# A change to a kernel

A Trainium2 kernel in Tile. Each change is traced through the code before it is run; then its result is given, and at the end why.

## The inputs

From the reference program:

~~~python
kernel_name = 'mk_decoder_postln_d4_seqx_r8_d5ea24'
~~~

The reference program's inputs, by name, type and shape:

~~~text
x: float32 [32, 64, 128]
ctx_1024: float32 [32, 64, 128]
mask_1x1xSxS2_bk0: bool [1, 1, 64, 64]
mask_Bx1x1xS2_ik0: int32 [32, 1, 1, 64]
mask_1x1xSxS2_ik0: int32 [1, 1, 64, 64]
L0_attn_wq: float32 [128, 128]
L0_attn_bq: float32 [128]
L0_attn_wk: float32 [128, 128]
L0_attn_bk: float32 [128]
L0_attn_wv: float32 [128, 128]
L0_attn_bv: float32 [128]
L0_attn_wo: float32 [128, 128]
L0_attn_bo: float32 [128]
L0_xattn_Wq_c: float32 [128, 128]
L0_xattn_bq_c: float32 [128]
L0_xattn_Wk_s: float32 [128, 128]
L0_xattn_bk_s: float32 [128]
L0_xattn_Wv_s: float32 [128, 128]
L0_xattn_bv_s: float32 [128]
L0_xattn_Wq_s: float32 [128, 128]
L0_xattn_bq_s: float32 [128]
L0_xattn_Wk_c: float32 [128, 128]
L0_xattn_bk_c: float32 [128]
L0_xattn_Wv_c: float32 [128, 128]
L0_xattn_bv_c: float32 [128]
L0_xattn_Wg: float32 [128, 256]
L0_xattn_bg: float32 [128]
L0_ffn_wqkv: float32 [2, 128, 1536]
L0_ffn_q_scale: float32 [2, 64]
L0_ffn_k_scale: float32 [2, 64]
L0_ffn_wo: float32 [2, 512, 128]
L0_ffn_ln_g: float32 [2, 128]
L0_ffn_ln_b: float32 [2, 128]
L0_ffn_w1: float32 [2, 128, 682]
L0_ffn_b1: float32 [2, 682]
L0_ffn_w2: float32 [2, 341, 128]
L0_ffn_b2: float32 [2, 128]
L1_attn_wq: float32 [1024, 128]
L1_attn_w_kv_down: float32 [64, 128]
L1_attn_w_k_up: float32 [1024, 64]
L1_attn_w_v_up: float32 [1024, 64]
L1_attn_wo: float32 [128, 1024]
L1_xattn_Wq: float32 [128, 128]
L1_xattn_Wk: float32 [128, 128]
L1_xattn_Wv: float32 [128, 128]
L1_xattn_Wo: float32 [128, 128]
L1_xattn_bo: float32 [128]
L1_ffn_Wr: float32 [8, 128]
L1_ffn_br: float32 [8]
L1_ffn_W1: float32 [8, 512, 128]
L1_ffn_b1: float32 [8, 512]
L1_ffn_W2: float32 [8, 128, 512]
L1_ffn_b2: float32 [8, 128]
L2_attn_Wq: float32 [128, 128]
L2_attn_bq: float32 [128]
L2_attn_Wk: float32 [128, 128]
L2_attn_bk: float32 [128]
L2_attn_Wv: float32 [128, 128]
L2_attn_bv: float32 [128]
L2_attn_Wo: float32 [128, 128]
L2_attn_bo: float32 [128]
L2_xattn_Wq: float32 [128, 128]
L2_xattn_bq: float32 [128]
L2_xattn_Wk: float32 [128, 128]
L2_xattn_bk: float32 [128]
L2_xattn_Wv: float32 [128, 128]
L2_xattn_bv: float32 [128]
L2_xattn_Wo: float32 [128, 128]
L2_xattn_bo: float32 [128]
L2_ffn_gate_w: float32 [128, 8]
L2_ffn_gate_b: float32 [8]
L2_ffn_w1: float32 [8, 128, 512]
L2_ffn_b1: float32 [8, 512]
L2_ffn_w2: float32 [8, 512, 128]
L2_ffn_b2: float32 [8, 128]
L3_attn_Wq: float32 [128, 128]
L3_attn_bq: float32 [128]
L3_attn_Wk: float32 [128, 128]
L3_attn_bk: float32 [128]
L3_attn_Wv: float32 [128, 128]
L3_attn_bv: float32 [128]
L3_attn_Wo: float32 [128, 128]
L3_attn_bo: float32 [128]
L3_attn_token_positions: int32 [256]
L3_xattn_Wq: float32 [128, 128]
L3_xattn_bq: float32 [128]
L3_xattn_Wk: float32 [128, 128]
L3_xattn_bk: float32 [128]
L3_xattn_Wv: float32 [128, 128]
L3_xattn_bv: float32 [128]
L3_ffn_kernel: bfloat16 [128, 128]
L3_ffn_input_scale: float32 [1]
L3_ffn_kernel_scale: float32 [1]
L3_ffn_bias: bfloat16 [128]
~~~

## The kernel

This version passes the check below. Parts that the changes do not touch are left out, as marked.

~~~python
import math
from contextlib import ExitStack
import ml_dtypes
import numpy as np
import concourse.bass as bass
import concourse.tile as tile
from concourse import mybir
from concourse._compat import with_exitstack
F32 = mybir.dt.float32
BF16 = mybir.dt.bfloat16
I32 = mybir.dt.int32
U8 = mybir.dt.uint8
U32 = mybir.dt.uint32
AF = mybir.ActivationFunctionType
ALU = mybir.AluOpType
AX = mybir.AxisListType
P = 128
B, S, D = 32, 64, 128
NT = B * S
NBLK = 4
TB = NT // NBLK
BPB = B // NBLK
TPB = TB // P
# ... lines 24 to 34 left out
def _constants():
# ... lines 36 to 73 left out
    base = (half + f(0.4 * 64)) / f(1.4 * 64)
# ... lines 75 to 95 left out
        self.rows, self.n, self.at, self.pieces = rows, 0, {}, []
# ... lines 97 to 99 left out
        self.at[name] = (self.n, a.shape[1], a.shape[0])
# ... lines 101 to 107 left out
def _packs(i):
# ... lines 109 to 116 left out
    first = ("ident", "ident2", "causal", "head4", "r0")
    late = ("first", "base1", "base2", "less1", "last2", "token", "rank8", "tri")
# ... lines 119 to 188 left out
    at = {n: pk.at for n, pk in packs.items()}
# ... lines 190 to 215 left out
def bc(ap, axis, n):
    ap = ap.unsqueeze(axis)
    shape = list(ap.shape)
    shape[axis] = n
    return ap.to_broadcast(shape)
class Steps:
    def __init__(self):
        self.work, self.fixed = {}, []
    def at(self, step, place, f):
        self.work.setdefault((step, place), []).append(f)
# ... lines 226 to 236 left out
class Decoder:
    def __init__(self, ctx, tc, ins, at, out):
        self.tc, self.nc, self.ins, self.at, self.out = tc, tc.nc, ins, at, out
        pool = lambda name, **k: ctx.enter_context(tc.tile_pool(name=name, bufs=1, **k))
        self.keep, self.work = pool("keep"), None
# ... lines 242 to 250 left out
    def sb(self, shape, tag, bufs, dt=F32):
        return self.work.tile(shape, dt, tag=tag, name=tag, bufs=bufs)
    def q2(self, shape, name, dt=F32):
        return self.work.tile(shape, dt, tag="q2", name=name, bufs=self.NQ[0])
    def q4(self, shape, name, dt=F32):
        return self.work.tile(shape, dt, tag="q4", name=name, bufs=self.NQ[1])
    def const(self, shape, name, dt=F32, bufs=1):
        return self.keep.tile(shape, dt, tag=name, name=name, bufs=bufs)
    def once(self, shape, name, dt=F32):
# ... lines 260 to 268 left out
        tag, bufs = self.ROTATING.get(name, ("w_" + name, 1))
# ... lines 270 to 280 left out
    def tt(self, out, a, b, op, eng=None):
        (eng or self.nc.vector).tensor_tensor(out=out, in0=a, in1=b, op=op)
    def setup(self):
# ... lines 284 to 330 left out
        for n in range(2):
            v = self.const([P, BPB, 8, 2, 9], f"v8_{n}")
            self.set_ones(v, nc.gpsimd)
            self.v8.append(v)
    def set_ones(self, v, eng):
        first = eng.memset(v, 0.0)
        eng.memset(v[0:64, :, :, 0, 8:9], 1.0)
        eng.memset(v[64:128, :, :, 1, 8:9], 1.0)
        return first.ins
    def clear(self, sp, first):
# ... lines 341 to 346 left out
        def part(dst, o, n, m, d):
            v = dst[o : o + P * n * m, :].rearrange("(p n m) d -> p n m d", n=n, m=m)
            i = self.nc.sync.dma_start(v, bc(zero[0][:, 0:m, 0:d], 1, n))
            self.cleared.append(i.ins)
        sp.at(first, 7, start)
        parts = [(self.sorted_x, i * P * 15, 5, 3, XR) for i in range(9)]
        parts += [(self.chosen_x, 0, 5, 1, XR), (self.token_y[1], 0, 16, 1, D)]
        for i, p in enumerate(parts):
            sp.at(first + 1 + 2 * i, 7, lambda p=p: part(*p))
    def ready_for(self, function, behind):
        self.nc.scalar.activation(self.sb([P, 1], "unused", 2), behind, function, scale=0.0)
    def rstd(self, var, n):
        nc = self.nc
        r = self.sb([P, TPB], "rstd", 4)
        nc.gpsimd.tensor_scalar(r[:, :n], var, EPS, None, ALU.add)
        self.tt(r[:, :n], r[:, :n], self.nhalf[:, :n], ALU.pow, nc.gpsimd)
        return r
    def layernorm(self, z, last=False):
        nc = self.nc
        st = self.sb([P, TPB, 6], "bnst", 3)
        mv = self.sb([P, TPB, 2], "bnmv", 3)
        for t in range(TPB):
            nc.vector.bn_stats(st[:, t, :], z[:, t, :])
        for t in range(TPB):
            nc.vector.bn_aggr(mv[:, t, :], st[:, t, :])
        r = self.rstd(mv[:, :, 1], TPB)
        x = self.const([P, TPB, D], "x", bufs=6)
        for t in range(TPB):
            nc.vector.tensor_scalar(
                x[:, t, :], z[:, t, :], mv[:, t, 0:1], r[:, t : t + 1], ALU.subtract, ALU.mult
            )
        if last:
# ... lines 379 to 387 left out
    def residual(self, x, row):
        r = self.q2([P, TPB, D], "resid")
        self.tt(r, x, bc(row, 1, TPB), ALU.add, self.nc.gpsimd)
        return r
    def norm(self, blk, z, pool=True, number=False, part=(0, TPB)):
        self.normed(blk, z, self.moments(blk, z, number, part), pool, part)
    def moments(self, blk, z, number=False, part=(0, TPB)):
        nc = self.nc
        t0, n = part
        st = self.sb([P, TPB, 6], "bnst", 3)
        mv = self.sb([P, TPB, 2], "bnmv", 3)
        for t in range(n):
            nc.vector.bn_stats(st[:, t, :], z[:, t0 + t, :])
        for t in range(n):
            nc.vector.bn_aggr(mv[:, t, :], st[:, t, :])
        r = self.rstd(mv[:, 0:n, 1], n)
        if t0 == 0:
            full = self.xfull[blk] = self.const([P, TPB, XR], "x", bufs=5)
            self.xt[blk], self.xT[blk] = full[:, :, 0:D], None
            if number:
                nc.gpsimd.tensor_copy(
                    full.bitcast(I32)[:, :, D:], bc(self.tokens[:, blk * TPB : (blk + 1) * TPB], 2, XR - D)
                )
        return mv, r
    def normed(self, blk, z, moments, pool=True, part=(0, TPB)):
        nc = self.nc
        (t0, n), (mv, r) = part, moments
        x = self.xt[blk]
        half = n // 2 if pool == "both" else 0
        if half or pool is None or pool:
            eng = nc.gpsimd if pool and not half else nc.vector
            for t in range(half, n):
                eng.tensor_scalar(
                    x[:, t0 + t, :], z[:, t0 + t, :], mv[:, t, 0:1], r[:, t : t + 1], ALU.subtract, ALU.mult
                )
        if half or pool is False:
            nb = self.negated(moments, n)
            for t in range(half or n):
                nc.scalar.activation(
                    x[:, t0 + t, :], z[:, t0 + t, :], AF.Identity, bias=nb[:, t : t + 1], scale=r[:, t : t + 1]
                )
    def negated(self, moments, n):
        mv, r = moments
        nb = self.sb([P, TPB], "nb", 3)
        self.nc.vector.scalar_tensor_tensor(nb[:, 0:n], mv[:, 0:n, 0], -1.0, r[:, 0:n], ALU.mult, ALU.mult)
# ... lines 433 to 436 left out
    def turn_x(self, blk, part=(0, TPB)):
        t0, n = part
# ... lines 439 to 445 left out
        t0, n = part
# ... lines 447 to 454 left out
    def attn8_prep(self, blk, w, src, rope, scale, setup, quick):
# ... lines 456 to 463 left out
        def turned(wname, bname, x, tab, o):
# ... lines 465 to 503 left out
        def values(v):
            x = src(blk)
            p3 = self.ps8("G", "vps").rearrange("p (b h d) -> p b h d", h=8, d=8)
            wv = w["wv"].rearrange("p (h u d) -> p h u d", u=2, d=8)
            for b in range(BPB):
                for u in range(2):
                    self.mm(p3[64 * u : 64 * u + 64, b], x[:, b * S : (b + 1) * S], wv[:, :, u, :])
            for u in range(2):
                r = slice(64 * u, 64 * u + 64)
                nc.scalar.copy(v[r, :, :, u, 0:8], p3[r])
        return got, (k_part, q_part, v_part), keys, values
    def attn8_scores(self, blk, pp, gg, prep, mask):
        nc = self.nc
        qT, kx = prep["q"], prep["k"]
        ps = self.ps8("S", "s8")
        kind, m = mask[0], mask[0] and getattr(self, mask[1])
        for h in range(2):
# ... lines 521 to 523 left out
            if kind == "all":
                self.mm(o.rearrange("p (h k) -> p h k", k=S), self.identb, bc(m, 1, 8), True, False)
            elif kind == "batch":
                n = blk * 4 + 2 * pp
                self.mm(o4, self.identb, bc(m[:, n : n + 2, :], 2, 4), True, False)
            elif kind == "heads":
                o2 = o.rearrange("p (n c) -> p n c", n=2)
                self.mm(o2, self.ident2, bc(m[:, g * 256 : (g + 1) * 256], 1, 2), True, False)
                low = m[0:64, 1024 + g * 256 : 1024 + (g + 1) * 256].rearrange("p (h k) -> p h k", k=S)[:, 0:4:2, :]
                self.mm(o4[:, :, 0:4:2, :], self.ident2[0:64, :], bc(low, 1, 2), False, False)
        for i in range(2):
            for j in range(2):
                for h in range(2):
                    r = slice(64 * gg + 32 * h, 64 * gg + 32 * h + 32)
                    for b2 in range(2):
# ... lines 539 to 541 left out
                        self.mm(o, qT[r, t], kx[j][r, :, t], kind is None, kind is None or (i == 1 and j == 1))
        s3 = ps.rearrange("p (h k) -> p h k", k=S)
        mx = self.sb([P, 16], "mx8", 4)
        nc.vector.tensor_reduce(mx, s3, AX.X, ALU.max)
        pr = self.q4([P, 16, S], "p8")
        self.tt(pr, s3, bc(mx, 2, S), ALU.subtract)
        return pr
    def attn8_turn(self, pr):
        flat = pr.rearrange("p h k -> p (h k)")
        out = []
        for h in range(2):
# ... lines 553 to 556 left out
            o = self.q2([P, 4, P], "pT")
            self.nc.scalar.copy(o, ps)
            out.append(o)
        return out
    def attn8(self, sp, base, name, src=None, rope=None, scale=1.0, row=None, mask=(None, None), has_out=True, split=False, number=False, turned=None, ahead=None, held=False):
# ... lines 562 to 568 stand in the diff
            if has_out and "bv" in w:
                ps = self.ps8("G", "bvps")
                self.mm(ps[:, 0:D], w["bv"].to_broadcast([P, P]), w["wo"])
                setup["row"] = self.sb([P, D], "borow", 2)
                self.tt(setup["row"], ps[:, 0:D], row, ALU.add)
            if rope is None and "bq" in w:
                setup["bqs"] = self.sb([P, 1], "bqs", 2)
                nc.vector.tensor_scalar(setup["bqs"], w["bq"], scale, None, ALU.mult)
        def prepare(blk, i):
            if i == 0 and blk not in prep:
                prep[blk] = self.attn8_prep(blk, setup["w"], src, rope, scale, setup, quick and blk == 0)
            prep[blk][1][i]()
        def early(blk, i):
            n = BPB * 8 * 2 * 9
            at = blk * (n + TB)
            if i == 0:
                prep[blk] = self.attn8_prep(blk, self.w[name], src, None, scale, setup, False)
                v = prep[blk][0]["v"] = self.big[:, at : at + n].rearrange("p (b h u d) -> p b h u d", h=8, u=2, d=9)
                self.after(self.set_ones(v, nc.vector if blk % 2 else nc.gpsimd), [self.summed])
                return
            got, _, keys, values = prep[blk]
# ... lines 590 to 592 left out
            else:
                values(got["v"])
        def score(n):
            m, gg = divmod(n, 2)
            blk, pp = divmod(m, 2)
            prs[n] = self.attn8_scores(blk, pp, gg, prep[blk][0], mask)
        def exps(n):
            nc.scalar.activation(prs[n], prs[n], AF.Exp)
        def turn_p(n):
            pTs[n] = self.attn8_turn(prs.pop(n))
        def values(n):
            m, gg = divmod(n, 2)
            blk, pp = divmod(m, 2)
            if gg == 0:
                os_[m] = self.ps8("G", "o8")
            o, v = os_[m], prep[blk][0]["v"]
            for i in range(2):
                for h in range(2):
                    for j in range(2):
                        hp = 4 * gg + 2 * h + j
                        c = i * 144 + hp * 18
                        for b2 in range(2):
                            self.mm(
                                o[64 * b2 : 64 * b2 + 64, c : c + 18],
                                pTs[n][h][:, 2 * i + j, 64 * b2 : 64 * b2 + 64],
                                v[:, 4 * pp + 2 * i + b2, hp].rearrange("p u d -> p (u d)"),
                            )
            pTs.pop(n)
            if gg:
                normal(m)
        def normal(m):
            o3 = os_.pop(m)[:, 0:288].rearrange("p (n h d) -> p n h d", n=2, d=9)
            rec = self.sb([P, 2, 16], "rec", 3)
            nc.vector.reciprocal(rec, o3[:, :, :, 8])
            a = self.sb([P, 2, D], "a256", 3)
            self.tt(a.rearrange("p n (h d) -> p n h d", d=8), o3[:, :, :, 0:8], bc(rec, 3, 8), ALU.mult)
            os_[m] = a
        def turn_a(m):
            ps = self.ps8("G", "aT")
            a = os_.pop(m)
            for i in range(2):
                nc.tensor.transpose(ps[:, i * P : (i + 1) * P], a[:, i, :], self.ident)
            aT = self.sb([P, 2, P], "aT", 2)
            nc.scalar.copy(aT, ps[:, 0:256].rearrange("p (n q) -> p n q", q=P))
            os_[m] = aT
        def resid(blk):
            rs[blk] = self.xt[blk] if setup["row"] is None else self.residual(self.xt[blk], setup["row"])
        def out(m):
            blk, i = divmod(m, 2)
            if i == 0:
                zs[blk] = self.q2([P, TPB, D], "z")
            z, x = (t[:, 2 * i : 2 * i + 2, :] for t in (zs[blk], rs[blk]))
            if has_out:
                ps = self.ps8("G", "y8")
                aT = os_.pop(m)
                for j in range(2):
                    self.mm(ps[:, j * D : (j + 1) * D], aT[:, j, :], setup["w"]["wo"])
                self.tt(z, ps[:, 0:256].rearrange("p (t d) -> p t d", d=D), x, ALU.add)
            else:
                self.tt(z, os_.pop(m), x, ALU.add, nc.vector if halved(blk) else nc.gpsimd)
        def halved(blk):
            return split and blk == NBLK - 1
        def turn(blk, part):
            if turned is None:
                self.turn_x(blk, part)
            else:
                turned(blk, part)
# ... lines 660 to 668 stand in the diff
            for i in range(3):
                for blk in range(m):
                    sp.at(step, place + 0.1 * i, lambda blk=blk, i=i: early(blk, i))
        for blk in range(NBLK):
            for i in range(3):
# ... lines 674 to 696 stand in the diff
        st, cols = [{} for _ in range(NBLK)], {}
        def start():
            w = self.w[name]
            for n, b, f in (("hbg", "bg", 0.5), ("bqc", "bqc", s), ("bqs", "bqs", s)):
                cols[n] = self.once([P, 1], "c_" + n)
                nc.vector.tensor_scalar(cols[n], w[b], f, None, ALU.mult)
# ... lines 703 to 713 left out
        def values(blk):
            w = self.w[name]
            xT, cT = self.xT[blk], self.ctxT[blk]
            v = st[blk]["v"] = self.q4([P, BPB, D], "vx")
            for h in range(2):
                ps = self.ps8("G", "vps")
                for j in range(4):
                    t = slice((4 * h + j) * S, (4 * h + j + 1) * S)
                    self.mm(ps[0:64, j * D : (j + 1) * D], cT[:, t], w["wvs"])
                    self.mm(ps[64:128, j * D : (j + 1) * D], xT[:, t], w["wvc"])
                nc.scalar.copy(v[:, 4 * h : 4 * h + 4, :], ps.rearrange("p (b d) -> p b d", d=D))
        def score(blk):
# ... lines 726 to 728 left out
            for n in range(4):
                for u, (q, k) in enumerate((("qc", "ks"), ("qs", "kc"))):
# ... lines 731 to 734 left out
            mx = self.sb([P, 8], "mx8", 4)
            nc.vector.tensor_reduce(mx, s3, AX.X, ALU.max)
            p = st[blk]["p"] = self.q2([P, 8, S], "px")
            self.tt(p, s3, bc(mx, 2, S), ALU.subtract)
            nc.scalar.activation(p, p, AF.Exp)
            sm = self.sb([P, 8], "rec", 3)
            nc.vector.tensor_reduce(sm, p, AX.X, ALU.add)
            nc.vector.reciprocal(sm, sm)
            self.tt(p, p, bc(sm, 2, S), ALU.mult, nc.gpsimd)
# ... lines 744 to 756 left out
        def gate(blk):
# ... lines 758 to 776 left out
        for blk in range(NBLK):
# ... lines 778 to 798 left out
    def scores64(self, qT, kT, nh):
# ... lines 800 to 812 left out
        mx = self.sb([P, 2, nh], "mx8", 4)
# ... lines 814 to 851 left out
    def tiles64(self, sp, first, n, project, twist, turn, nh, wo, done):
        st = {}
# ... lines 854 to 870 left out
        def values(i):
            pTs, v = st[i]
            st[i] = self.values64(pTs, v)
        def out(i):
            oT = st.pop(i)
            if i % 2 == 0:
                ys[i // 2] = self.ps8("G", "y64")
            y = ys[i // 2][:, (i % 2) * D : (i % 2 + 1) * D]
            w = wo(i)
            for m in range(nh):
                self.mm(y, oT[m // 4][:, m % 4, :], w[:, m * D : (m + 1) * D], m == 0, m == nh - 1)
            if i % 2:
                done(i, ys.pop(i // 2)[:, 0:256].rearrange("p (t d) -> p t d", d=D))
# ... lines 884 to 889 left out
    def local_transformer(self, sp, base, names):
        nc = self.nc
        cur, tabs = {}, []
        def tables():
# ... lines 894 to 911 left out
        def where(i):
            return i // 16, (i // 4) % NBLK, i % 4
        def project(i):
# ... lines 915 to 929 left out
            rn = self.sb([P, 16], "rn", 3)
            nc.vector.tensor_reduce(rn, sq, AX.X, ALU.add)
# ... lines 932 to 934 left out
        def twist(i, t):
# ... lines 936 to 939 left out
            self.tt(t1, t1, bc(rn, 2, 64), ALU.mult, nc.gpsimd)
            return t1
        def turn(t1):
            qk = []
            for c in range(2):
                d = self.q2([P, 4, P], f"qk{c}")
                self.turned64(t1[:, 8 * c : 8 * c + 8, :], d)
                qk.append([d])
            return qk
# ... lines 949 to 955 left out
        def normed(l, blk):
            x1 = x1s[l, blk]
            xs = self.q2([P, TPB, D], "xs")
            sh = self.ps8("G", "shps")[:, 0:256].rearrange("p (t d) -> p t d", d=64)
            self.mm(sh, self.c["shift"], x1[:, :, 64:128])
            nc.scalar.copy(xs[:, :, 0:64], x1[:, :, 0:64])
            nc.scalar.copy(xs[:, :, 64:128], sh)
            st = self.sb([P, TPB, 6], "bnst", 3)
            mv = self.sb([P, TPB, 2], "bnmv", 3)
            for t in range(TPB):
                nc.vector.bn_stats(st[:, t, :], xs[:, t, :])
                nc.vector.bn_aggr(mv[:, t, :], st[:, t, :])
            r = self.rstd(mv[:, :, 1], TPB)
            for t in range(TPB):
                nc.vector.tensor_scalar(
                    xs[:, t, :], xs[:, t, :], mv[:, t, 0:1], r[:, t : t + 1], ALU.subtract, ALU.mult
                )
            ff[l, blk] = xs
# ... lines 974 to 982 left out
        def hidden(l, blk):
            w, hT = self.w[names[l]], ff[l, blk]
            hs = []
            for j, (o, n) in enumerate(HCH):
# ... lines 987 to 991 left out
                nc.vector.scalar_tensor_tensor(ge[:n], ap[:n], w[f"b1a_{j}"], ge[:n], ALU.add, ALU.mult)
                hs.append(ge)
            ff[l, blk] = hs
        def second(l, blk):
            w, hs = self.w[names[l]], ff.pop((l, blk))
            x1 = x1s.pop((l, blk))
# ... lines 998 to 1001 left out
            for t in range(TPB):
                for j, (o, n) in enumerate(HCH):
# ... lines 1004 to 1008 left out
            else:
                self.norm(blk, x2, pool=False)
        sp.at(base - 1, 6, tables)
        self.tiles64(sp, base, 32, project, twist, turn, 4, lambda i: self.w[names[i // 16]]["wo"], done)
        for l in range(2):
            for blk in range(NBLK):
                n = base + 16 * l + 4 * blk
# ... lines 1016 to 1019 left out
    def latent_attn(self, sp, base, name):
        nc = self.nc
        tab = self.c["r1"].rearrange("p (c s d) -> p c s d", c=2, d=64)
        lats, zs = {}, {}
# ... lines 1024 to 1028 left out
        def project(i):
# ... lines 1030 to 1035 left out
            for c in range(2):
# ... lines 1037 to 1044 left out
                qk.append(self.rope64(ps, full(tab[:, c, 0, :]), full(tab[:, c, 1, :])))
# ... lines 1046 to 1055 left out
        def turn(qk):
            out = []
            for c in range(2):
                d = [self.q2([P, 4, P], f"qk{c}") for _ in range(2)]
                for h in range(2):
                    self.turned64(qk[c][:, 8 * h : 8 * h + 8, :], d[h])
                out.append(d)
            return out
        def done(i, y):
            blk, t = divmod(i, TPB)
            if t == 1:
                zs[blk] = self.q2([P, TPB, D], "z")
            r = slice(t - 1, t + 1)
            self.tt(zs[blk][:, r, :], y, self.xt[blk][:, r, :], ALU.add)
            if t == TPB - 1:
                self.norm(blk, zs.pop(blk), pool=False)
        self.tiles64(sp, base, 16, project, lambda i, t: t, turn, 8, lambda i: self.w[name]["wo"], done)
        for blk in range(NBLK):
            sp.at(base + 4 * blk - 1, 7, lambda blk=blk: latent(blk))
            sp.at(base + 4 * blk + 9, 3, lambda blk=blk: self.turn_x(blk))
    def compared(self, lg, gated):
        n = lg.shape[1]
        mx = self.sb([P, TPB], "rmx", 4)[:, 0:n]
        self.nc.vector.tensor_reduce(mx, lg, AX.X, ALU.max)
        if gated:
# ... lines 1081 to 1087 stand in the diff
            sm = self.sb([P, TPB], "rmx", 4)[:, 0:n]
            nc.vector.tensor_reduce(sm, lg, AX.X, ALU.add)
            nc.vector.reciprocal(sm, sm)
# ... lines 1091 to 1099 stand in the diff
    def tally(self, st, t0, n, base):
        before = st["before", t0] = self.sb([P, TPB + 1, 8], "before", 3)
        last = st.get("sum", base)
        self.nc.gpsimd.tensor_copy(before[:, 0, :], last)
        for t in range(n):
            self.tt(before[:, t + 1, :], last, st["oh"][:, t0 + t, :], ALU.add)
            last = before[:, t + 1, :]
        st["sum"] = last
    def rank(self, st, t0, n):
        ps = self.ps8("G", "inc")[:, 0 : n * NEXP]
        oh = st["oh"][:, t0 : t0 + n, :]
        self.mm(ps, self.c["tri"], oh.rearrange("p t e -> p (t e)"), True, False)
        self.mm(ps, self.ones, st["before", t0][:, 0:n, :].rearrange("p t e -> p (t e)"), False, True)
        return ps.rearrange("p (t e) -> p t e", e=8)
    def rows_of(self, st, t0, n, pos):
# ... lines 1115 to 1124 stand in the diff
        ).ins
        for d in done:
            self.tc.declare_no_dep(i, d, reason="rows of different tokens")
        self.after(i, behind)
        done.append(i)
# ... lines 1130 to 1135 left out
    def routed(self, sp, st, ready, wr, br, base, rows, dst, bound, gated):
        def logits(t0, i):
            if i == 0:
                st["lg", t0] = self.sb([P, TPB, 8], "lg", 3)
            blk, t = divmod(t0 + i, TPB)
            ps = self.ps8("G", "rps")[:, 0:16].rearrange("p (t e) -> p t e", e=8)
            for j in range(2):
                self.mm(ps[:, j, :], self.xT[blk][:, (t + j) * P : (t + j + 1) * P], wr)
            self.tt(st["lg", t0][:, i : i + 2, :], ps, bc(br, 1, 2), ALU.add)
        def compare(t0, n):
            st["mx", t0] = self.compared(st["lg", t0][:, 0:n, :], gated)
        def choose(t0, n):
            if t0 == 0:
# ... lines 1149 to 1156 stand in the diff
                dst, self.xfull[blk][:, i, :], st["at", t0][:, t : t + 1], st["done"], self.cleared, bound
# ... lines 1158 to 1178 stand in the diff
    def sorted_experts(self, sp, name, ready, fetched, tiles, back):
        nc = self.nc
        k = dict(done=[], y=[])
        wts, xg, st, ys, z = {}, {}, {}, {}, {}
# ... lines 1183 to 1188 left out
        def rows(t0, n):
            self.rows_of(k, t0, n, self.rank(k, t0, n))
        def tables():
# ... lines 1192 to 1200 left out
            for i, n in enumerate((1, 2, 4)):
# ... lines 1202 to 1206 left out
            self.tt(past, bc(cur, 1, NTL), bc(self.c["first"], 2, 8), ALU.is_le)
            table = k["table"] = self.once([P, 2, NTL], "tiles", I32)
            jump = self.once([P, 8], "jump")
            nc.vector.tensor_scalar(jump, size, -1.0, float(NT), ALU.mult, ALU.add)
            moved = self.q2([P, NTL, 8], "moved")
            self.tt(moved, past, bc(jump, 1, NTL), ALU.mult)
            rows = self.once([P, NTL], "tile_rows")
            nc.vector.tensor_reduce(rows, moved, AX.X, ALU.add)
            self.tt(table[:, 1, :], rows, self.c["first"], ALU.add)
            ex = self.once([P, NTL], "tile_expert")
            nc.vector.tensor_reduce(ex, past, AX.X, ALU.add)
            nc.vector.tensor_scalar(table[:, 0, :], ex, float(NEXP - 1), float(EROW), ALU.min, ALU.mult)
            for j in range(NTL):
                if j % 3 == 0:
                    xg[j // 3] = self.q2([P, 3, XR], "xsorted")
                row = number(1, j, SORTED - P, mybir.EngineType.SP)
# ... lines 1223 to 1225 left out
        def number(i, j, most, engine):
# ... lines 1227 to 1238 left out
        def turn(j):
            ps = self.ps8("G", "xsT")
            nc.tensor.transpose(ps[:, 0:P], xg[j // 3][:, j % 3, 0:D], self.ident)
            xT = self.sb([P, P], "xsT", 3)
            nc.scalar.copy(xT, ps[:, 0:P])
            st[j] = xT
# ... lines 1245 to 1257 left out
        def second(j):
            h, (_, w2) = st.pop(j), wts.pop(j)
# ... lines 1260 to 1266 left out
            at = xg[j // 3].bitcast(U32)[:, j % 3, D : D + 1]
            self.scatter(self.token_y[0], y, at, k["y"], [], NT - 1)
            weights(j + AHEAD)
        def tile_(j):
            if j == 0:
                turn(0)
                turn(1)
            if j + 2 < NTL:
                turn(j + 2)
            hidden(j)
            if j:
                second(j - 1)
            if j == NTL - 1:
                second(j)
# ... lines 1281 to 1283 left out
        def added(b):
            self.tt(z[b], z[b], self.xt[b], ALU.add)
            if b:
                k["moments", b] = self.moments(b, z[b])
            else:
                self.norm(b, z.pop(b), "both")
        def negated(b):
            k["nb", b] = self.negated(k["moments", b], TPB)
        def ended(b):
            self.scaled(self.xt[b], z.pop(b), k.pop(("moments", b))[1], k.pop(("nb", b)), TPB)
        self.routed(
# ... lines 1295 to 1301 stand in the diff
        for b in range(NBLK):
            if b:
                sp.at(*back[b][0], lambda b=b: rows_back(b))
            sp.at(*back[b][1], lambda b=b: added(b))
# ... lines 1306 to 1309 left out
    def capacity_experts(self, sp, name, ready, fetched, tiles, back):
        nc = self.nc
        k = dict(done=[], y=[])
        xg, st, ys, z = {}, {}, {}, {}
# ... lines 1314 to 1321 left out
        def rows(t0, n):
            ps = self.rank(k, t0, n)
            over = self.sb([P, TPB, 8], "over", 2)[:, 0:n, :]
            self.tt(over, ps, bc(self.c["last2"], 1, n), ALU.is_gt)
            pos = self.sb([P, TPB, 8], "pos", 2)[:, 0:n, :]
            nc.vector.scalar_tensor_tensor(pos, over, 65536.0, ps, ALU.mult, ALU.add)
            self.rows_of(k, t0, n, pos)
        def loads():
            self.ready_for(AF.Gelu_apprx_tanh, k["gate"][:, NTT - 1 : NTT])
            v = self.chosen_x.rearrange("(e p) d -> p e d", p=CAP)
            for g in range(0, NEXP, 3):
                n = min(3, NEXP - g)
                xg[g // 3] = self.q2([P, 3, XR], "chosen")
                self.load_after(xg[g // 3][0:CAP, 0:n, :], v[:, g : g + n, :], k["done"])
        def turn(e):
            ps = self.ps8("G", "xsT")
            nc.tensor.transpose(ps[:, 0:CAP], xg[e // 3][0:CAP, e % 3, 0:D], self.ident[0:CAP, 0:CAP])
            st[e] = self.sb([P, P], "xsT", 3)[:, 0:CAP]
            nc.scalar.copy(st[e], ps[:, 0:CAP])
        def hidden(e):
# ... lines 1342 to 1345 left out
            self.tt(h, hp, bc(self.w[name]["b1"][:, 4 * e : 4 * e + 4], 2, CAP), ALU.add)
            nc.scalar.activation(h, h, AF.Gelu_apprx_tanh)
            st[e] = h
        def second(e):
            h, w = st.pop(e), wts[e]
# ... lines 1351 to 1359 left out
            at = xg[e // 3].bitcast(U32)[0:CAP, e % 3, D : D + 1]
            self.scatter(self.token_y[1], y, at, k["y"], self.cleared, NT - 1)
        def tile_(e):
            if e == 0:
                turn(0)
                turn(1)
            if e + 2 < NEXP:
                turn(e + 2)
            hidden(e)
            if e:
                second(e - 1)
            if e == NEXP - 1:
                second(e)
# ... lines 1373 to 1375 left out
        def added(b):
            for t in range(TPB):
                n = b * TPB + t
                nc.vector.scalar_tensor_tensor(
                    z[b][:, t, :], z[b][:, t, :], k["gate"][:, n : n + 1], self.xt[b][:, t, :], ALU.mult, ALU.add
                )
            if b:
                k["moments", b] = self.moments(b, z[b])
            else:
                self.norm(b, z.pop(b), "both")
        def negated(b):
            k["nb", b] = self.negated(k["moments", b], TPB)
        def ended(b):
            self.scaled(self.xt[b], z.pop(b), k.pop(("moments", b))[1], k.pop(("nb", b)), TPB)
        self.routed(
            sp, k, ready, self.w[name]["wr"], self.rows["l2f_br"], "base2", rows, self.chosen_x, NS - 1, True
# ... lines 1392 to 1398 stand in the diff
        for b in range(NBLK):
            if b:
                sp.at(*back[b][0], lambda b=b: rows_back(b))
            sp.at(*back[b][1], lambda b=b: added(b))
# ... lines 1403 to 1406 left out
    def masks(self):
# ... lines 1408 to 1412 left out
        nc.vector.tensor_scalar(self.mask1, m8, 0.0, MASKED, ALU.is_equal, ALU.mult)
# ... lines 1414 to 1417 left out
        nc.vector.tensor_scalar(sub, s32, 0.0, MASKED, ALU.is_equal, ALU.mult)
# ... lines 1419 to 1423 left out
        nc.vector.tensor_scalar(self.mask3, p32, 0.0, MASKED, ALU.is_equal, ALU.mult)
        self.tt(self.mask3, self.mask3, bc(sub, 1, B // 2), ALU.min)
    def high(self, dst, v):
        self.nc.vector.tensor_scalar(dst.bitcast(I32), v.bitcast(I32), -4096, None, ALU.bitwise_and)
    def scale_parts(self, s):
        nc = self.nc
        p = self.sb([P, 4], "sparts", 2)
        nc.vector.reciprocal(p[:, 0:1], s)
        nc.vector.tensor_scalar(p[:, 1:2], p[:, 0:1], -1.0, None, ALU.mult)
# ... lines 1433 to 1435 left out
    def rounding(self, dst, x, h, p, n):
        nc = self.nc
        e, m = (self.q2([P, n], name) for name in ("qe", "em"))
        def remainder():
            nc.vector.scalar_tensor_tensor(e, h, p[:, 2:3], x, ALU.mult, ALU.subtract)
            nc.vector.scalar_tensor_tensor(e, h, p[:, 3:4], e, ALU.mult, ALU.add)
        def quotient():
            nc.vector.scalar_tensor_tensor(e, e, p[:, 1:2], h, ALU.mult, ALU.add)
# ... lines 1444 to 1451 left out
    def fp8_linear(self, sp, base, prepared):
        nc = self.nc
        k, parts, xq, ybs, zs, ms = {}, {}, {}, {}, {}, {}
# ... lines 1455 to 1468 left out
        def kernel():
            for f in self.rounding(k["q"], k.pop("kin"), k.pop("h"), k.pop("by"), D):
# ... lines 1471 to 1477 left out
        def step(t0):
            parts[t0].pop(0)()
        def product(t0, n):
            blk, t = divmod(t0, TPB)
            y = self.ps8("G", "y2")[:, 0 : n * P]
            q = xq.pop(t0)
# ... lines 1484 to 1488 left out
        def summed(t0, n):
            blk, t = divmod(t0, TPB)
            yb = ybs.pop(t0)
            self.tt(yb, yb, bc(k["bias"], 1, n), ALU.add)
            if t == 0:
                zs[blk] = self.q2([P, TPB, D], "z")
            self.tt(
                zs[blk][:, t : t + n, :], yb, self.xt[blk][:, t : t + n, :], ALU.add, nc.gpsimd if n == TPB else nc.vector
            )
        def moments(t0, n):
            blk, t = divmod(t0, TPB)
            ms[t0] = self.last_moments(zs[blk][:, t : t + n, :], n)
        def negated(t0, n):
            if n == TPB:
                ms[t0] += (self.negated(ms[t0], n),)
        def ended(t0, n):
            blk, t = divmod(t0, TPB)
            x = self.q2([P, TPB, D], "last")[:, 0:n, :]
            z, (mv, r, *nb) = zs[blk][:, t : t + n, :], ms.pop(t0)
            if nb:
                self.scaled(x, z, r, nb[0], n)
            else:
                for i in range(n):
                    nc.vector.tensor_scalar(
                        x[:, i, :], z[:, i, :], mv[:, i, 0:1], r[:, i : i + 1], ALU.subtract, ALU.mult
# ... lines 1514 to 1532 stand in the diff
            for place, f in zip(at, fs):
                sp.at(*place, f)
        return start
    def last_moments(self, z, n):
        nc = self.nc
        st = self.sb([P, TPB, 6], "bnst", 3)
        mv = self.sb([P, TPB, 2], "bnmv", 3)
        for t in range(n):
            nc.vector.bn_stats(st[:, t, :], z[:, t, :])
        for t in range(n):
            nc.vector.bn_aggr(mv[:, t, :], st[:, t, :])
        return mv, self.rstd(mv[:, 0:n, 1], n)
@with_exitstack
def decoder_kernel(ctx: ExitStack, tc: tile.TileContext, ins, at, out):
    k = Decoder(ctx, tc, ins, at, out)
    k.setup()
# ... lines 1549 to 1551 left out
    late = lambda sp, step, name: sp.at(step, 0, lambda: k.w.update({name: k.load_pack(name)}))
    sp = Steps()
# ... lines 1554 to 1557 left out
    late(sp, 14, "l2x")
    n = 14 + 9
    k.local_transformer(sp, n, ("l0f0", "l0f1"))
    late(sp, n + 9, "l0f1")
    k.latent_attn(sp, n + 32, "l1a")
    late(sp, n + 28, "l1a")
    n = n + 48
    k.attn8(sp, n, "l1x", c, scale=s8, row=rows["l1x_bo"], mask=("all", "mask1"), split=True, number=True)
    ready, n = n + 8, n + 21
    tiles = [(n, 0.1 + 0.1 * j) for j in range(NTL)]
    n = n + 4
    back = [
        (None, (n - 4, 3.5), (n - 4, 3.6)), ((n - 4, 3.7), (n - 1, 5), (n + 1, 2.5)),
# ... lines 1571 to 1577 stand in the diff
    k.attn8(sp, n + 16, "l2x", c, scale=s8, row=rows["l2x_bo"], split=True, number=True, ahead=ahead)
    late(sp, n + 12, "l3a")
    late(sp, n + 28, "l3x")
    n = n + 16
    ready, n = n + 8, n + 21
    tiles = [(n, 0.1 + 0.1 * j) for j in range(NEXP)]
    n = n + 4
    back = [
        (None, (n - 4, 3.5), (n - 4, 3.6)), ((n - 4, 3.7), (n - 1, 5), (n + 1, 2.5)),
        ((n + 1, 4.5), (n + 3, 6), (n + 5, 3.5)), ((n + 5, 4.5), (n + 7, 6), (n + 9, 3.5)),
# ... lines 1588 to 1597 stand in the diff
    with (
        tc.tile_pool(name="work", bufs=1) as k.work,
        tc.tile_pool(name="psum", bufs=1, space=bass.MemoryType.PSUM) as k.psum,
        tc.manual_schedule(engines={mybir.EngineType.PE}),
    ):
        sp.run(lambda: tc.manual_schedule(engines={mybir.EngineType.DVE, mybir.EngineType.Activation}))
def kernel(**inputs):
    import concourse.bacc as bacc
    from concourse.bass_utils import run_bass_kernel_spmd
    arrays, at = _host(inputs)
    nc = bacc.Bacc("TRN2", target_bir_lowering=False, num_devices=1)
    ins = {
        n: nc.dram_tensor(f"in_{n}_dram", a.shape, mybir.dt.from_np(a.dtype), kind="ExternalInput").ap()
# ... lines 1611 to 1617 left out
~~~

## The check

Each version is built for the chip and then run in the instruction-level simulator with its race detector on. The run must end, and the outputs must be finite and agree with the reference within bounds. A version can fail by a data race, a semaphore race, a deadlock, NaN or inf, wrong values, a read of memory that it has not written, or a refusal by the build. The simulator fills memory that was never written with NaN and refuses most reads of bytes that still belong to an earlier tile. Tile gives a tile its slot at its first write; tiles of one tag take their slots in the order in which the code first writes them, while other ready work may be reordered; a deadlock over slots is found when the kernel is built. The race detector takes semaphore waits and drains, with what follows from them, as order. Queue order serves between TensorE's matmuls and transposes, except in the row-tile case below; on another engine it does not order a compute instruction's write after an earlier compute instruction's read, whatever the distance. It also counts as data races, when nothing orders them, two engines on one PSUM bank and 32-partition quadrant, reads included; two matmuls from different row tiles of one tiling mode into one bank and quadrant; and two Pool instructions in which different Q7 cores both read or both write the same 16 partitions, the cores being counted from each operand's start partition. A wait on an engine's compute instruction covers its earlier compute instructions. Most reads of SBUF or PSUM bytes last written under another tensor's name are refused, padding included.

## Change 1, to the kernel above

~~~diff
--- before.py
+++ after.py
@@ -562,7 +562,7 @@
         nc = self.nc
         quick = src is None
         src = src or (lambda b: self.xT[b])
-        setup, prep, prs, pTs, os_, zs, rs = {}, {}, {}, {}, {}, {}, {}
+        setup, prep, prs, pTs, os_, zs, rs, ms = {}, {}, {}, {}, {}, {}, {}, {}
         def start():
             w = setup["w"] = self.w[name]
             setup["row"] = row
@@ -660,9 +660,17 @@
         def normal_x(m):
             blk, i = divmod(m, 2)
             if halved(blk):
-                self.norm(blk, zs[blk], None, number, (2 * i, 2))
+                ms[i] = self.moments(blk, zs[blk], number, (2 * i, 2))
+            elif i == 1 and split and blk == NBLK - 2 and not has_out:
+                ms["last"] = self.moments(blk, zs[blk], number)
+                self.normed(blk, zs[blk], ms["last"], True, (0, 2))
             elif i == 1:
                 self.norm(blk, zs.pop(blk), True, number)
+        def normal_rest(i):
+            self.normed(NBLK - 1, zs[NBLK - 1], ms.pop(i), None, (2 * i, 2))
+        def last_rest():
+            mv, r = ms.pop("last")
+            self.normed(NBLK - 2, zs.pop(NBLK - 2), (mv[:, 2:4], r[:, 2:4]), None, (2, 2))
         sp.at(base - 4, 2.4 if held else 3, start)
         if ahead:
             step, place, m = ahead
@@ -674,23 +682,32 @@
                 n = base + 4 * blk - 4
                 at = (n + 1 + (i + 1) // 2, 4 + i % 2 / 2) if held and blk else (n + i, 4)
                 sp.at(*at, lambda blk=blk, i=i: prepare(blk, i))
-            sp.at(base + 4 * blk + 2, 5.5, lambda blk=blk: resid(blk))
+            sp.at(base + 4 * blk + (1 if split and not has_out else 2), 5.5, lambda blk=blk: resid(blk))
             if halved(blk):
-                sp.at(base + 17, 5.5, lambda blk=blk: turn(blk, (0, 2)))
-                second = (base + 20, 6) if turned is None else (base + 18, 3.2)
-                sp.at(*second, lambda blk=blk: turn(blk, (2, 2)))
+                sp.at(*((base + 16, 6.5) if turned is None else (base + 16, 5.8)), lambda blk=blk: turn(blk, (0, 2)))
+                sp.at(*((base + 17, 6.5) if turned is None else (base + 17, 2.1)), lambda blk=blk: turn(blk, (2, 2)))
+                sp.at(*((base + 16, 6.4) if turned is None else (base + 16, 5.3)), lambda: normal_rest(0))
+                sp.at(*((base + 17, 6.4) if turned is None else (base + 17, 2)), lambda: normal_rest(1))
             else:
-                sp.at(base + 4 * blk + 8, 6, lambda blk=blk: turn(blk, (0, TPB)))
+                at = (base + 4 * blk + 8, 6) if has_out or blk < NBLK - 2 else (base + 16, 4.1)
+                sp.at(*at, lambda blk=blk: turn(blk, (0, TPB)))
+        if split and not has_out:
+            sp.at(base + 15, 0.4, last_rest)
         for n in range(4 * NBLK):
             sp.at(base + n, 0, lambda n=n: score(n))
             sp.at(base + n, 6.5 if held or ahead else 0.01, lambda n=n: exps(n))
-            sp.at(base + n + 2, 2, lambda n=n: turn_p(n))
-            sp.at(base + n + 2, 5, lambda n=n: values(n))
+            end = split and n == 4 * NBLK - 1
+            sp.at(*((base + n + 1, 4) if end else (base + n + 2, 2)), lambda n=n: turn_p(n))
+            sp.at(*((base + n + 1, 6.1 if has_out else 5.6) if end else (base + n + 2, 5)), lambda n=n: values(n))
         for m in range(2 * NBLK):
+            end = split and m == 2 * NBLK - 1
+            n = base + 2 * m + 4
             if has_out:
-                sp.at(base + 2 * m + 4, 1, lambda m=m: turn_a(m))
-            sp.at(base + 2 * m + 4, 3, lambda m=m: out(m))
-            sp.at(base + 2 * m + 4, 3.01 if has_out or halved(m // 2) else 5.5, lambda m=m: normal_x(m))
+                sp.at(*((n - 1, 0.5) if end else (n, 1)), lambda m=m: turn_a(m))
+            soon = split and not has_out and m == 2 * NBLK - 3
+            sp.at(*((n - 1, 1 if has_out else 0.1) if end else (n, 0.2 if soon else 3)), lambda m=m: out(m))
+            late = 3.01 if has_out or halved(m // 2) else 0.3 if soon else 5.5
+            sp.at(*((n - 1, 1.01 if has_out else 0.2) if end else (n, late)), lambda m=m: normal_x(m))
     def gated_xattn(self, sp, base, name):
         nc = self.nc
         s = 1.0 / math.sqrt(D)
@@ -1081,7 +1098,7 @@
             self.tt(lg, lg, bc(mx, 2, 8), ALU.subtract)
             self.nc.scalar.activation(lg, lg, AF.Exp)
         return mx
-    def route(self, lg, mx, oh, gate=None):
+    def route(self, lg, mx, gate=None):
         nc = self.nc
         n = lg.shape[1]
         if gate is not None:
@@ -1091,9 +1108,12 @@
             self.tt(lg, lg, bc(sm, 2, 8), ALU.mult)
             mx = gate
             nc.vector.tensor_reduce(mx, lg, AX.X, ALU.max)
+        self.tt(lg, lg, bc(mx, 2, 8), ALU.is_equal)
+        self.tt(lg, lg, bc(self.c["rank8"], 1, n), ALU.mult)
+    def first_of(self, lg, oh):
+        nc = self.nc
+        n = lg.shape[1]
         rank = bc(self.c["rank8"], 1, n)
-        self.tt(lg, lg, bc(mx, 2, 8), ALU.is_equal)
-        self.tt(lg, lg, rank, ALU.mult)
         rk = self.sb([P, TPB], "rmx", 4)[:, 0:n]
         nc.vector.tensor_reduce(rk, lg, AX.X, ALU.max)
         self.tt(oh, rank, bc(rk, 2, 8), ALU.is_equal)
@@ -1115,10 +1135,9 @@
         nc = self.nc
         own = self.sb([P, TPB, 8], "own", 2)[:, 0:n, :]
         self.tt(own, pos, st["oh"][:, t0 : t0 + n, :], ALU.mult)
-        slot = self.sb([P, TPB], "slot_f", 2)[:, 0:n]
-        nc.vector.tensor_reduce(slot, own, AX.X, ALU.add)
-        at = st["at", t0] = self.sb([P, TPB], "slot", 4, U32)
-        nc.vector.tensor_copy(at[:, 0:n], slot)
+        slot = st["slot", t0] = self.sb([P, TPB], "slot_f", 3)
+        nc.vector.tensor_reduce(slot[:, 0:n], own, AX.X, ALU.add)
+        st["at", t0] = self.sb([P, TPB], "slot", 4, U32)
     def scatter(self, dst, src, at, done, behind, bound):
         i = self.nc.gpsimd.indirect_dma_start(
             dst, bass.IndirectOffsetOnAxis(at, 0), src, None, bounds_check=bound, oob_is_err=False
@@ -1149,8 +1168,13 @@
                 st["oh"] = self.once([P, NTT, 8], "oh_all")
                 st["gate"] = self.once([P, NTT], "gate_all")
             t = slice(t0, t0 + n)
-            self.route(st.pop(("lg", t0))[:, 0:n, :], st.pop(("mx", t0)), st["oh"][:, t, :], st["gate"][:, t] if gated else None)
+            self.route(st["lg", t0][:, 0:n, :], st.pop(("mx", t0)), st["gate"][:, t] if gated else None)
+        def chosen(t0, n):
+            self.first_of(st.pop(("lg", t0))[:, 0:n, :], st["oh"][:, t0 : t0 + n, :])
             self.tally(st, t0, n, self.c[base])
+        def places(t0, t):
+            nc = self.nc
+            nc.vector.tensor_copy(st["at", t0][:, t : t + 1], st["slot", t0][:, t : t + 1])
         def scatter(t0, t):
             blk, i = divmod(t0 + t, TPB)
             self.scatter(
@@ -1158,21 +1182,21 @@
             )
         n = ready
         pieces = [
-            (0, 4, (n + 1, 1.5), (n + 1, 4.5), (n + 1, 5.6), (n + 3 + gated, 1.5), [(n + 3 + gated + t // 2, 2.5 + t % 2 * 3) for t in range(4)]),
-            (4, 4, (n + 5, 1.5), (n + 5, 4.5), (n + 5, 5.6), (n + 7 + gated, 1.5), [(n + 7 + gated + t // 2, 2.5 + t % 2 * 3) for t in range(4)]),
-            (8, 4, (n + 9, 1.5), (n + 9, 4.5), (n + 9, 5.6), (n + 10, 3.3), [(n + 10, 3.4)] * 4),
-            (12, 2, (n + 10, 0.5), None, (n + 10, 0.6), (n + 10, 3.6), [(n + 10, 3.7)] * 2),
-            (14, 2, (n + 12, 7), None, (n + 12, 7.1), (n + 12, 8), [(n + 12, 8)] * 2),
+            (0, 4, [(n + 1, 1.5), (n + 1, 4.5)], (n + 1, 5.6), (n + 2, 5.6), (n + 3, 5.6), (n + 4, 1.5), [(n + 4 + t // 2, 2.5 + t % 2 * 3) for t in range(4)]),
+            (4, 4, [(n + 5, 1.5), (n + 5, 4.5)], (n + 5, 5.6), (n + 6, 5.6), (n + 7, 5.6), (n + 8, 3.5), [(n + 8, 3.6), (n + 8, 5.5), (n + 8, 6.3), (n + 8, 6.9)]),
+            (8, 4, [(n + 9, 1.1), (n + 9, 1.2)], (n + 9, 1.3), (n + 9, 4.1), (n + 9, 4.2), (n + 9, 4.3), [(n + 9, 4.4)] * 4),
+            (12, 2, [(n + 9, 4)], (n + 9, 4.05), (n + 9, 6), (n + 9, 6.1), (n + 9, 6.2), [(n + 9, 6.3)] * 2),
+            (14, 2, [(n + 9, 7)], (n + 9, 7.1), (n + 9, 7.2), (n + 9, 7.3), (n + 9, 7.4), [(n + 9, 7.5)] * 2),
         ]
-        for t0, m, first, second, chosen, ranked, scattered in pieces:
-            sp.at(*first, lambda t0=t0: logits(t0, 0))
-            if second:
-                sp.at(*second, lambda t0=t0: logits(t0, 2))
-            sp.at(*chosen, lambda t0=t0, m=m: compare(t0, m))
-            late = 2 * (gated and t0 < 2 * TPB)
-            sp.at(chosen[0] + late, 0.5 if late else chosen[1], lambda t0=t0, m=m: choose(t0, m))
+        for t0, m, logit, compared, first, second, ranked, scattered in pieces:
+            for i, at in enumerate(logit):
+                sp.at(*at, lambda t0=t0, i=i: logits(t0, 2 * i))
+            sp.at(*compared, lambda t0=t0, m=m: compare(t0, m))
+            sp.at(*first, lambda t0=t0, m=m: choose(t0, m))
+            sp.at(*second, lambda t0=t0, m=m: chosen(t0, m))
             sp.at(*ranked, lambda t0=t0, m=m: rows(t0, m))
             for t, at in enumerate(scattered):
+                sp.at(*at, lambda t0=t0, t=t: places(t0, t))
                 sp.at(*at, lambda t0=t0, t=t: scatter(t0, t))
     def token_rows(self, i, b):
         return self.token_y[i][b * TB : (b + 1) * TB, :].rearrange("(t p) d -> p t d", p=P)
@@ -1295,7 +1319,7 @@
             sp, k, ready, self.w[name]["wr"], self.rows["l1f_br"], "base1", rows, self.sorted_x, None, False
         )
         sp.at(*fetched, fetch)
-        sp.at(ready + 12, 8.1, tables)
+        sp.at(ready + 9, 8.1, tables)
         for j, at in enumerate(tiles):
             sp.at(*at, lambda j=j: tile_(j))
         sp.at(tiles[-1][0], tiles[-1][1] + 0.05, lambda: rows_back(0))
@@ -1392,7 +1416,7 @@
         )
         for step, place, experts in fetched:
             sp.at(step, place, lambda experts=experts: fetch(experts))
-        sp.at(ready + 12, 8.1, loads)
+        sp.at(ready + 9, 8.1, loads)
         for e, at in enumerate(tiles):
             sp.at(*at, lambda e=e: tile_(e))
         sp.at(tiles[-1][0], tiles[-1][1] + 0.05, lambda: rows_back(0))
@@ -1514,19 +1538,15 @@
                     )
             nc.sync.dma_start(o[:, t0 : t0 + n, :], x)
         sp.at(*prepared, weights)
-        sp.at(prepared[0], prepared[1] + 0.5, kernel)
-        pieces = []
-        for b in range(NBLK - 2):
-            s = base + 4 * b
-            end = [(s + 5, 0.5), (s + 7, 0.6), (s + 8, 0.5), (s + 8, 6.4)]
-            if b:
-                end = [(s + 5, 3.32), (s + 5, 3.33), (s + 5, 3.34), (s + 5, 3.35)]
-            pieces.append((4 * b, 4, [(s + i, 1.6) for i in range(4)] + [(s + 4, 4.5)] + end))
-        s = base + 8
-        pieces.append((8, 4, [(s, 1.6 + 0.01 * i) for i in range(4)] + [(s, 5.6), (s, 5.7), (s + 1, 3.3), (s + 1, 3.31), (s + 1, 3.31)]))
-        s = base + 9
-        pieces.append((12, 2, [(s, 3.1 + 0.01 * i) for i in range(4)] + [(s, 3.4), (s, 3.41), (s, 3.7), (s, 3.71), (s, 3.71)]))
-        pieces.append((14, 2, [(s, 3.5 + 0.01 * i) for i in range(4)] + [(s, 3.6), (s, 3.61), (s, 3.8), (s, 3.81), (s, 3.81)]))
+        sp.at(prepared[0] + 2, prepared[1], kernel)
+        s = base - 9
+        pieces = [
+            (0, 4, [(s + 9 + i, 1.6) for i in range(4)] + [(s + 13, 4.5), (s + 14, 5.8), (s + 16, 5.5), (s + 17, 0.3), (s + 17, 3.9)]),
+            (4, 4, [(s + 13, 1.6), (s + 14, 1.6), (s + 16, 3.1), (s + 16, 5.4), (s + 16, 5.9), (s + 17, 3.25), (s + 17, 5.6), (s + 17, 5.65), (s + 17, 6.0)]),
+            (8, 4, [(s + 17, 1), (s + 17, 4), (s + 17, 4.1), (s + 17, 4.2), (s + 17, 4.3), (s + 17, 5.4), (s + 17, 5.5), (s + 17, 6), (s + 17, 6.1)]),
+            (12, 2, [(s + 17, 3 + 0.01 * i) for i in range(4)] + [(s + 17, 3.05), (s + 17, 4.4), (s + 17, 4.5), (s + 17, 5.7), (s + 17, 5.7)]),
+            (14, 2, [(s + 17, 3.1 + 0.01 * i) for i in range(4)] + [(s + 17, 3.2), (s + 17, 5.1), (s + 17, 5.2), (s + 17, 5.8), (s + 17, 5.8)]),
+        ]
         for t0, n, at in pieces:
             fs = [lambda t0=t0: step(t0)] * 4
             fs += [lambda f=f, t0=t0, n=n: f(t0, n) for f in (product, summed, moments, negated, ended)]
@@ -1571,7 +1591,6 @@
         ((n + 1, 4.5), (n + 3, 6), (n + 5, 3.5)), ((n + 5, 4.5), (n + 7, 6), (n + 9, 3.5)),
     ]
     k.sorted_experts(sp, "l1f", ready, (n - 16, 7), tiles, back)
-    prepared = (n - 4, 0.15)
     sp.fixed.append((n - 1, n + 33))
     k.attn8(sp, n, "l2a", scale=s8, row=rows["l2a_bo"], mask=("heads", "alibi"), held=True)
     ahead = (n - 4, 2.6, 3)
@@ -1588,10 +1607,10 @@
     ]
     fetched = [(n - 14, 7, (5, 6, 7)), (n - 14, 7.1, (0, 1)), (n - 12, 7, (2, 3, 4))]
     k.capacity_experts(sp, "l2f", ready, fetched, tiles, back)
-    sp.fixed.append((n - 1, n + 33))
+    sp.fixed.append((n - 1, n + 60))
     k.attn8(sp, n, "l3a", rope=k.c["r3"], row=rows["l3a_bo"], mask=("all", "causal"), held=True)
     ahead = (n - 4, 2.6, 4)
-    turned = k.fp8_linear(sp, n + 16 + 9, prepared)
+    turned = k.fp8_linear(sp, n + 16 + 9, (19, 7.5))
     k.attn8(
         sp, n + 16, "l3x", c, scale=s8, row=rows["l3x_bv"], mask=("batch", "mask3"), has_out=False, split=True, turned=turned, ahead=ahead
     )
~~~

### Trace

1. The hunks, in order.
 - attn8 gains a dict `ms`.
 - `normal_x` is split into moments now and normalisation later. It adds `normal_rest`, `last_rest` and views `mv[:, 2:4]`, `r[:, 2:4]`; tags bnst, bnmv (3 slots), rstd (4), x (5).
 - resid, turn, turn_p, values, turn_a, out and normal_x get new step/place pairs; tags q2 and pT, PSUM tag G.
 - `route` is cut into `route` and `first_of`, both on lg and rmx.
 - `rows_of` leaves the float slot in slot_f (2 to 3 buffers) and only names the U32 tile "slot" (4).
 - `routed` gains `chosen` and `places`, with a new pieces table.
 - `tables` and `loads` move from ready+12 to ready+9.
 - fp8_linear gets a new pieces table, and `kernel` moves two steps after `weights`.
 - `prepared` becomes (19, 7.5), and the last `sp.fixed` range grows from n+33 to n+60.

2. `ms` and the last block of l3x (base b, has_out False). `out(6)` is at (b+16, 3) and `normal_x(6)` at 3.01, which writes ms[0]. `normal_rest(0)` is at 5.3 and the turn at 5.8. `values(15)` is at (b+16, 5.6) and ends in `normal(7)`. `out(7)` is at (b+17, 0.1), `normal_x(7)` at 0.2, `normal_rest(1)` at 2, and the turn of (2,2) at 2.1. Every producer precedes its reader. `zs[3]` is no longer popped, so both halves find it.

3. Block 2 of l3x. `values(11)` at (b+13, 5) gives os_[5]; `out(5)` is at (b+14, 0.2) and `normal_x(5)` at 0.3. That call keeps `ms["last"]` and normalises tiles 0 and 1. `last_rest` at (b+15, 0.4) passes `mv[:, 2:4]` with part (2, 2). In `normed`, t = 0, 1 then reads mv columns 2 and 3 and writes x columns 2 and 3, so the indices agree. The turn follows at (b+16, 4.1).

4. resid moved a step earlier: for l3x, blk 3 at (b+13, 5.5). Is `self.xt[3]` there, and not yet replaced? l3a finishes block 3 at its base+18, which is b+2, and `moments` replaces `xt[3]` only at (b+16, 3.01). That is in order.

5. Routing. `compare`, `choose` (is_equal, times rank8), then `chosen` (`first_of`, `tally`), then `rows`, then `places`/`scatter`. For t0=8 these are n+9 at 1.3, 4.1, 4.2 and 4.3 after logits at 1.1 and 1.2. For t0=14 logits come at 7 and rows at 7.4. lg lives: t0=8 from 1.1 to 4.2, t0=12 from 4 to 6.1, t0=14 from 7; at most two are live against 3 slots. `tally` runs in the order 0, 4, 8, 12, 14, so `st["sum"]` accumulates as before.

6. Is the U32 "slot" tile read before it is written? `places(t0, t)` copies column t from `st["slot", t0]`, and it is registered just before `scatter(t0, t)` with the same key, whose list `at` appends in order. Each scatter reads only column t, so no unwritten column is read. slot_f columns 0:n are written by the reduce. The tensor_copy from fp32 to U32 on VectorE is the same cast as earlier, on one column.

7. fp8 schedule with s = base - 9 = b. Piece 0 turns at (b+8, 6) and steps at b+9..12. Piece 4 turns at (b+12, 6) and steps from (b+13, 1.6). Piece 8 turns at (b+16, 4.1) and steps from (b+17, 1). Piece 12 turns at (b+16, 5.8) and steps at (b+17, 3). Piece 14 turns at (b+17, 2.1) and steps at 3.1. `parts` is therefore filled before each pop. `summed(12)` at 4.4 creates zs[3] before `summed(14)` at 5.1.

8. Do the moments tiles fit? `last_moments` takes `mv = self.sb([P, TPB, 2], "bnmv", 3)`. In step b+17 the order by place is:
 - moments(12) at 4.5,
 - moments(14) at 5.2,
 - moments(8) at 5.5,
 - moments(4) at 5.6,
 - negated(4) at 5.65,
 - ended(12) at 5.7,
 - ended(14) at 5.8,
 - negated(8) at 6.
 
 The earlier holders are gone: piece 0's mv is last read by negated at 0.3, and ms[1] by `normal_rest(1)` at 2.

9. Who still needs each of the three slots at 5.6? For pieces 12 and 14, `negated` does nothing because `if n == TPB` fails with n = 2. So `nb` is empty and `ended` takes the else branch, whose `nc.vector.tensor_scalar` reads `mv[:, i, 0:1]`, at 5.7 and 5.8. For piece 8, `self.negated(ms[t0], n)` reads `mv[:, 0:n, 0]` on VectorE at 6. All three slots are live, and each last read is written after moments(4).

10. Can those reads overtake? The `nc.vector.bn_aggr` of moments(4) is the first write of a fourth bnmv tile, so it needs a slot there. `sp.fixed.append((n - 1, n + 60))` with n the base of l3a covers b+17 = n+33. `sp.run` is handed `tc.manual_schedule(engines={mybir.EngineType.DVE, mybir.EngineType.Activation})` for the fixed ranges, so VectorE keeps the written order. The body of `run` is left out; that keys are run in (step, place) order follows from the rest of the code, which depends on it. The releasing instructions are all VectorE instructions behind the blocked bn_aggr, and the Trainium skill's PSUM page calls the VectorE queue strict FIFO. The bn_aggr waits for a slot that only later instructions of its own queue can free.

11. Is the count at odds with the removed table? There, piece 12 had moments at 3.7 and ended at 3.71, piece 14 at 3.8 and 3.81, and piece 8 at 3.3 and 3.31. Each mv was released right after it was made, so 3 slots were ample. The new table holds four at once.

12. Other tags near the finding. rstd has 4 slots; r of pieces 12, 14, 8 and 4 make four, after r(0) ends at 3.9, so it just fits. bnst is read only by the neighbouring bn_aggr. `kernel` at (21, 7.5) and the storage of `k["kin"]` rest on left-out lines. The q2 count NQ[0] is left out too, so no total can be formed.

13. Weighing. The routing split and the attention tail trace cleanly. The four-deep bnmv use in step b+17 against 3 slots, with VectorE in fixed order, is a cycle on every schedule and should be met when the slots are assigned, before any value is computed. The forecast is a slot deadlock found by the build.

Verdict before the run: it deadlocks (chance of passing: 6 in 100).

### Result

The version deadlocked.

~~~text
DeadlockException: Deadlock detected!
Tile bnmv_16566 (needed by I-16571, InstBNStatsAggregate from kernel.py::1563) is waiting for a slot of tag 'bnmv' (without tag= or offset=, a tile's tag is its name) of pool 'work' (bufs=3); all of that tag's slots are held by bnmv_16530, bnmv_16541, bnmv_16553.
If the tiles on a line above must be live at the same time, raise bufs= for their tag or give some of them another tag.
  line 1633, in kernel: with tile.TileContext(nc) as tc:
~~~

## Trying a fix

Steps 8 to 10 found it: 'bnmv' with bufs=3 has its slots held by bnmv_16530, bnmv_16541 and bnmv_16553, matching pieces 12, 14 and 8. The waiting bnmv_16566 is piece 4's. Placing its moments after both two-tile `ended` calls frees slots without new SBUF.

~~~diff
--- before.py
+++ after.py
@@ -1543,5 +1543,5 @@
         pieces = [
             (0, 4, [(s + 9 + i, 1.6) for i in range(4)] + [(s + 13, 4.5), (s + 14, 5.8), (s + 16, 5.5), (s + 17, 0.3), (s + 17, 3.9)]),
-            (4, 4, [(s + 13, 1.6), (s + 14, 1.6), (s + 16, 3.1), (s + 16, 5.4), (s + 16, 5.9), (s + 17, 3.25), (s + 17, 5.6), (s + 17, 5.65), (s + 17, 6.0)]),
+            (4, 4, [(s + 13, 1.6), (s + 14, 1.6), (s + 16, 3.1), (s + 16, 5.4), (s + 16, 5.9), (s + 17, 3.25), (s + 17, 5.85), (s + 17, 5.9), (s + 17, 6.0)]),
             (8, 4, [(s + 17, 1), (s + 17, 4), (s + 17, 4.1), (s + 17, 4.2), (s + 17, 4.3), (s + 17, 5.4), (s + 17, 5.5), (s + 17, 6), (s + 17, 6.1)]),
             (12, 2, [(s + 17, 3 + 0.01 * i) for i in range(4)] + [(s + 17, 3.05), (s + 17, 4.4), (s + 17, 4.5), (s + 17, 5.7), (s + 17, 5.7)]),
~~~

At 5.85 pieces 12 and 14 have had their last VectorE reads, at 5.7 and 5.8, so only piece 8 still holds a bnmv slot. Piece 4's `negated` at 5.9 still precedes its `ended` at 6.0, and the order of the four `ended` calls is unchanged. rstd pressure falls. The remaining risk is a later fault that the deadlock hid: the q2 total rests on NQ[0], which is left out, and races were never checked. Chance of passing: 77 in 100.

The patched version passed the check.

The run confirms that the reordered piece 4 removes the slot cycle, and no second fault appeared in the check; the patched version was not run on a chip. It cures the fault and keeps the rest of the change. It gives up only the early places of piece 4's `moments` and `negated`, now behind the `ended` calls of pieces 12 and 14. A fourth `bnmv` slot at every site would be another place to mend, untested here.

## Why change 1 failed

A tile takes its slot at its first write, and tiles of one tag are first written in code order; both rules are the check's. In a manually ordered VectorE stream a first write therefore must not wait for a read placed behind it. Before the change, the former table read each of pieces 8, 12 and 14 out 0.01 after its moments, so three `bnmv` slots sufficed.

On a chip. The build stops while the instructions are being ordered, so no program exists and nothing reaches a chip.

The trace in hindsight. Steps 8 to 11 decided it, and they hold. Step 1 is false where it lists `pT` as a tag: `self.q2([P, 4, P], "pT")` gives `pT` as a name under the tag `q2`. Step 2 is false where it says "`zs[3]` is no longer popped": the old halved branch already called `self.norm(blk, zs[blk], None, number, (2 * i, 2))` without a pop, so nothing changed there. Step 10 rested on the left-out body of `run` for the order of places; the message names no piece, but three held `bnmv` tiles and a fourth waiting at a `bn_aggr` fit that order. Step 12 left `NQ[0]` and the storage of `k["kin"]` open on left-out lines. The message does not touch them, and the patched version passed with both as they stood.

To carry over. When work on a manually ordered engine is moved, list the first writes and last reads of each rotating tag in the new order. Where a first write needs a slot beyond `bufs`, the read that frees one must neither stand behind that write on the same queue nor depend on anything that does.
